# A change to a kernel

A Trainium2 kernel in raw Bass. Each change is traced through the code before it is run; then its result is given, and at the end why.

## The inputs

From the reference program:

~~~python
kernel_name = 'mk_adj_ffn_d1_adj_r2_1a37ab'
_drawn_inputs = setup_inputs
def setup_inputs(seed: int=0):
    np.random.seed(seed)
    _w = jnp.asarray
    def _rec_inputs():
        import jax
        import jax.numpy as jnp
        _gk = jax.random.key(seed)
        x = -0.0002422 + 1 * jax.random.normal(jax.random.fold_in(_gk, 1), (128, 128, 128), jnp.float32)
        _a = jax.random.bernoulli(jax.random.fold_in(_gk, 2), 0.125, (128, 128, 128))
        _a = jnp.logical_or(_a, jnp.swapaxes(_a, -1, -2))
        _a = jnp.logical_or(_a, jnp.eye(128, dtype=bool))
        adj = _a.astype(jnp.int32)
        return (x, adj)
    x, adj = _rec_inputs()
    def _L0_gnn_setup():
        import jax, jax.numpy as jnp
        import numpy as np
        NEG_INF = -9000000000000000.0
        LEAKY_SLOPE = 0.2
        key = jax.random.key(seed)
        k1, k2, k3, k4, k5, k6 = jax.random.split(key, 6)
        B, N, D = (256, 200, 128)
        hidden = jax.random.normal(k1, (B, N, D), dtype=jnp.float32)
        adj = jax.random.randint(k2, (B, N, N), 0, 5, dtype=jnp.int32)
        a0 = jax.random.normal(k3, (D,), dtype=jnp.float32)
        a1 = jax.random.normal(k4, (D,), dtype=jnp.float32)
        a2 = jax.random.normal(k5, (D,), dtype=jnp.float32)
        a3 = jax.random.normal(k6, (D,), dtype=jnp.float32)
        return {'hidden': hidden, 'adj': adj, 'a0': a0, 'a1': a1, 'a2': a2, 'a3': a3}
    _L0_gnn_all = _L0_gnn_setup()
    _L0_gnn_in = {k: v for k, v in _L0_gnn_all.items() if k in ('a0', 'a1', 'a2', 'a3')}
    del _L0_gnn_all
    def _L0_ffn_setup():
        import jax, jax.numpy as jnp
        import numpy as np
        D_MODEL = 128
        N_EXPERTS = 16
        HIDDEN = 256
        SCALE = 0.02
        key = jax.random.key(seed)
        ks = jax.random.split(key, 5)
        x = jax.random.normal(ks[0], (4, 4096, D_MODEL), dtype=jnp.float32)
        gate_w = jax.random.normal(ks[1], (D_MODEL, N_EXPERTS), dtype=jnp.float32) * SCALE
        gate_b = jnp.zeros((N_EXPERTS,), dtype=jnp.float32)
        w1 = jax.random.normal(ks[2], (N_EXPERTS, D_MODEL, HIDDEN), dtype=jnp.float32) * SCALE
        w2 = jax.random.normal(ks[3], (N_EXPERTS, D_MODEL, HIDDEN), dtype=jnp.float32) * SCALE
        w3 = jax.random.normal(ks[4], (N_EXPERTS, HIDDEN, D_MODEL), dtype=jnp.float32) * SCALE
        return {'x': x, 'gate_w': gate_w, 'gate_b': gate_b, 'w1': w1, 'w2': w2, 'w3': w3}
    _L0_ffn_all = _L0_ffn_setup()
    _L0_ffn_in = {k: v for k, v in _L0_ffn_all.items() if k in ('gate_w', 'gate_b', 'w1', 'w2', 'w3')}
    del _L0_ffn_all
    return {'x': x, 'adj': adj, 'L0_gnn_a0': _L0_gnn_in['a0'], 'L0_gnn_a1': _L0_gnn_in['a1'], 'L0_gnn_a2': _L0_gnn_in['a2'], 'L0_gnn_a3': _L0_gnn_in['a3'], 'L0_ffn_gate_w': _L0_ffn_in['gate_w'], 'L0_ffn_gate_b': _L0_ffn_in['gate_b'], 'L0_ffn_w1': _L0_ffn_in['w1'], 'L0_ffn_w2': _L0_ffn_in['w2'], 'L0_ffn_w3': _L0_ffn_in['w3']}
def setup_inputs(seed=0):
    import zlib
    import numpy as np
    out = dict(_drawn_inputs(seed))
    spreads = {'L0_ffn_gate_b': (0.0, 0.8)}
    factors = {'L0_ffn_gate_w': 8.0, 'L0_ffn_w1': 8.0, 'L0_ffn_w2': 8.0, 'L0_ffn_w3': 8.0}
    for name, (base, spread) in spreads.items():
        noise = np.random.default_rng([zlib.crc32(name.encode()), seed]).standard_normal(out[name].shape)
        drawn = base * np.exp(spread * noise) if base else spread * noise
        out[name] = jnp.asarray(drawn.astype(out[name].dtype))
    for name, factor in factors.items():
        out[name] = (out[name] * factor).astype(out[name].dtype)
    return out
~~~

## The kernel

This version passes the check below. Parts that the changes do not touch are left out, as marked.

~~~python
import concourse.bass as bass
from concourse import mybir
from contextlib import ExitStack
import math
def gnn_then_moe(nc: bass.Bass, x, adj, a0, a1, a2, a3, gate_w, gate_b, w1, w2, w3, out):
    f32, bf16, i32, u32, u16 = (mybir.dt.float32, mybir.dt.bfloat16, mybir.dt.int32, mybir.dt.uint32,
                                mybir.dt.uint16)
    ALU, ACT, AX = mybir.AluOpType, mybir.ActivationFunctionType, mybir.AxisListType.X
    ds = bass.ds
    P = 128
    B, N, D = x.shape
    E, _, H = w1.shape
    K = 4
    T = 4
    G = B // T
    C = T * D
    TOP = 2
    EPS = 1e-5
    SLOPE = 0.2
    NEG_INF = -9e15
    TOKENS = B * N
    HC = H // P
    ROW = D + 6
    ROW2 = ROW + D
    RSTD, SHIFT, G0, SLOT1, G1, DEST = range(D, ROW)
    GATE = [G0, G1]
    W2 = 2 * P
    EW = 2 * H + HC * D
    UNIT = 1024
    AREA = 18 * UNIT
    IDLE = AREA - 3 * W2
    ROWS = E // 2 * AREA
    UP = 2 * H
    S = 12
    SURE = (TOKENS - E * (W2 - 1)) // W2
    PAIRS = TOKENS // W2 - SURE
    TILES = SURE + E // 2 + PAIRS
    TURNS_EACH = TILES // S
    BITS = 18
    MARK = 1 << BITS
    NOWHERE = 1 << 26
    EARLY = G - 6
    EARLY_TURNS = (EARLY * T * P - E * (W2 - 1)) // W2 // S
    LAST = 5
    FREE = 3
    LISTS = 10
    PADS = LISTS + 7
    def spread(a, b):
        n, k = len(a) + len(b), len(a)
        return [a[(i + 1) * k // n - 1] if (i + 1) * k // n > i * k // n else b[i - i * k // n] for i in range(n)]
    wholes = [("whole", i) for i in range(SURE)]
    lones = [("lone", i) for i in range(E // 2)]
    mixed = [("mixed", i) for i in range(PAIRS)]
    first = EARLY_TURNS * S
    TILE = wholes[:first] + spread(mixed[:-LAST], spread(lones, wholes[first:])) + mixed[-LAST:]
    COPIES = [sum({"whole": 1, "lone": 0, "mixed": 2}[TILE[i][0]] for i in range(j % S, j + 1, S))
              for j in range(TILES)]
    HB, SB, XQ = 4, 6, 6
    T2 = 2 * T
    first_list = nc.dram_tensor("first_list", (ROWS, ROW), f32, kind="Internal").ap()
    second_list = nc.dram_tensor("second_list", (ROWS, ROW2), f32, kind="Internal").ap()
    x_v = x.rearrange("b n d -> n b d")
    adj_v = adj.rearrange("b n m -> n b m")
    table_row = nc.dram_tensor("table_row", (P, TOP), i32, kind="Internal").ap()
    out_rows = out.rearrange("b n d -> (b n) d")
    ctx = ExitStack()
    with ctx:
        def sb(name, shape, dt=f32):
            return ctx.enter_context(nc.sbuf_tensor(name, shape, dt))
        def pb(name, shape, dt=f32):
            return ctx.enter_context(nc.psum_tensor(name, shape, dt))
        def sem(name):
            return ctx.enter_context(nc.semaphore(name))
        X = sb("X", [P, XQ, C])
# ... lines 75 to 113 left out
        before = sb("before", [P, TOP * E], bf16)
# ... lines 115 to 180 left out
        TURNS = 4
        xin = sb("xin", [P, S, 2, ROW2])
# ... lines 183 to 186 left out
        bank = [pb(f"bank{i}", [P, 512]) for i in range(4)]
        psS = pb("psS", [P, T, K * D])
        psT, psE, psO, psL = bank
        psG = [psS[:, 0, :], psS[:, 1, :]]
        psU = [psS[:, 2, :], psS[:, 3, :]]
        psX = [psT[:, 0:W2], psT[:, W2:2 * W2]]
        psY = [psO, psE]
        s_const = sem("s_const")
        s_const2 = sem("s_const2")
        s_base = sem("s_base")
        s_small = sem("s_small")
        s_x = [sem(f"s_xg{i}") for i in range(XQ)]
        s_adj = [sem(f"s_adj{i}") for i in range(2)]
# ... lines 200 to 222 left out
        s_x1 = sem("s_x1")
        s_st2 = sem("s_st2")
        s_x1Tp = sem("s_x1Tp")
        s_x1T = sem("s_x1T")
        s_wmean = sem("s_wmean")
        s_gwc = sem("s_gwc")
        s_scaled = sem("s_scaled")
        s_L = sem("s_L")
        s_logit = sem("s_logit")
# ... lines 232 to 238 left out
        s_hit = sem("s_hit")
# ... lines 240 to 265 left out
        s_xn = [sem(f"s_xn{i}") for i in range(TURNS)]
# ... lines 267 to 273 left out
        s_y = [sem(f"s_y{i}") for i in range(TURNS)]
        s_z = [sem(f"s_z{i}") for i in range(S)]
        CONSTS = 11
        AT = 2 * T * E
        def stage_v(p):
            return stage[:, p, :].rearrange("p (t c) -> p t c", t=T)
        def stage_pair(j):
            return stage[:, ds(2 * j % SB, 2), :].rearrange("p a (t c) -> p (a t) c", t=T)
        def wait(eng, s, value):
            if not isinstance(value, int) or value > 0:
                eng.wait_ge(s, value)
# ... lines 285 to 289 left out
        LAST_LAG = 1
        def steps(body):
            for s in range(-1, G + LAST_LAG):
                body(s, lambda lag: 0 <= s - lag < G)
        def pair(s, lag):
            return (s - lag) // 2 if 0 < s - lag < G and (s - lag) % 2 else None
        def norms(s):
            return slice(0 if s + 1 < G else 1, 2 if 0 <= s - 4 < G else 1)
        def tiles(eng, body, ahead, r, turns=1, between=None):
            first, end = r * TILES, (r + 1) * TILES
            def fixed(j):
                body(j // S, j % S, lambda d: first <= j + d < end)
            at, last = first // S + turns, (end - 2) // S
            for j in range(first - ahead, at * S):
                fixed(j)
                if between:
                    between(j)
            with eng.Fori(at, last) as n:
                for u in range(S):
                    body(n, u, lambda d: True)
            for j in range(last * S, end + 1):
                fixed(j)
        def wait_in(eng, n, u, d):
            wait(eng, s_in[(u + d) % S], (n + (u + d) // S + 1) * 32)
        def done(eng, sems, n, u, d):
            wait(eng, sems[(u + d) % TURNS], n * (S // TURNS) + (u + d) // TURNS + 1)
        block = ctx.enter_context(nc.Block())
        @block.sync
        def _(sp):
# ... lines 319 to 352 left out
            def early_word(r, j):
                return sp.value_load(etable_i[0:1, ds(2 * j, 1)])
            def unit_word(r, i):
                return sp.value_load(table_i[0:1, ds(i, 1), r])
            def whole_word(r, j):
                return unit_word(r, 2 * j)
            def lone_word(r, e):
                return sp.value_load(lone_i[0:1, r, e:e + 1])
            def rows_of(word):
                return nc.s_assert_within(word & (MARK - 1), 0, ROWS - W2,
                                          skip_runtime_bounds_check_because="places lie in their area")
            def copy_weights(word, u, a):
                e = (word >> BITS) & (E - 1)
                sp.dma_start(we[:, u, a, :], wts[:, ds(e * EW, UP)]).then_inc(s_we[u], 16)
            LISTS = ((first_list, ROW), (second_list, ROW2))
# ... lines 368 to 431 left out
        def _(pool):
# ... lines 433 to 460 left out
            nc.gpsimd.memset(takensum[:, :], 0.0).then_inc(s_const, 1)
            def places_and_norms(g):
                wait(pool, s_scat[g % SB], g // SB * (T * 16))
                pool.wait_ge(s_sh, g + 6)
                nc.gpsimd.tensor_copy(stage_v(g % SB)[:, :, DEST].bitcast(i32), dest[:, ds(g * T, T)]
                                      ).then_inc(s_dest, 1)
                nc.gpsimd.tensor_copy(stage_v(g % SB)[:, :, RSTD:SHIFT + 1], norm[:, g % 2, 1, :, :]
                                      ).then_inc(s_dest, 1)
            def norms_of(s):
                ln, b = norms(s), s % 2
                wait(pool, s_st1, min(s + 2, G))
                wait(pool, s_st2, s - 3)
                nc.gpsimd.tensor_scalar(veps[:, b, ln, :], stats[:, b, ln, :, 2], 1.0 / D, EPS, ALU.mult, ALU.add
                                        ).then_inc(s_ve, 1)
                wait(pool, s_sh, s + 1)
                nc.gpsimd.tensor_scalar(negmean[:, ln, :], stats[:, b, ln, :, 1], -1.0, None, ALU.mult
                                        ).then_inc(s_neg, 1)
                pool.wait_ge(s_ve, s + 2)
                wait(pool, s_h, min(s, G))
                wait(pool, s_scaled, s - 5)
                wait(pool, s_dest, 2 * (s - 6) + 2)
                nc.gpsimd.tensor_tensor(norm[:, b, ln, :, 0], veps[:, b, ln, :], minus_half[:, ln, :],
                                        ALU.pow).then_inc(s_rs, 1)
                pool.wait_ge(s_rs, s + 2)
                pool.wait_ge(s_neg, s + 2)
                nc.gpsimd.tensor_tensor(norm[:, b, ln, :, 1], negmean[:, ln, :], norm[:, b, ln, :, 0], ALU.mult
                                        ).then_inc(s_sh, 1)
            def second_gate(j):
                grp = stage_pair(j)
                pool.wait_ge(s_g1, j + 1)
                nc.gpsimd.tensor_tensor(grp[:, :, G1], e2[:, j % 2, :], grp[:, :, G0], ALU.mult).then_inc(s_g2, 1)
            def send(g):
                pool.wait_ge(s_dest, 2 * g + 2)
                pool.wait_ge(s_slot, g // 2 + 1)
                pool.wait_ge(s_g2, g // 2 + 1)
                for t in range(T):
                    pool.indirect_dma_start(
                        first_list[:, :], bass.IndirectOffsetOnAxis(ap=slot[:, g % SB, t:t + 1], axis=0),
                        stage_v(g % SB)[:, t, :], None).then_inc(s_scat[g % SB], 16)
            def step(s, on):
                if on(5):
                    places_and_norms(s - 5)
                norms_of(s)
                if pair(s, 6) is not None:
                    second_gate(pair(s, 6))
                if on(7):
                    send(s - 7)
            def ratio(j):
                pool.wait_ge(s_gap, j + 1)
                wait(pool, s_g2, j - 1)
                nc.gpsimd.tensor_tensor(e2[:, j % 2, :], euler[:, :], gap[:, j % 2, :], ALU.pow).then_inc(s_e2p, 1)
            steps(step)
            places_and_norms(G - 4)
            norms_of(G + 1)
            second_gate(G // 2 - 3)
            send(G - 6)
            places_and_norms(G - 3)
            norms_of(G + 2)
            send(G - 5)
            places_and_norms(G - 2)
            norms_of(G + 3)
            places_and_norms(G - 1)
            def last_groups(j):
                if j == 0:
                    ratio(G // 2 - 2)
                if j == 3:
                    second_gate(G // 2 - 2)
                    send(G - 4)
                if j == 4:
                    send(G - 3)
                if j == 5:
                    ratio(G // 2 - 1)
                if j == 8:
                    second_gate(G // 2 - 1)
                    send(G - 2)
                if j == 9:
                    send(G - 1)
            def first_out(n, u, on):
# ... lines 539 to 564 left out
        def _(act):
            act.wait_ge(s_const, CONSTS)
            nc.scalar.activation(unused[:, :], minus_half[:, 0, :], ACT.Exp)
            def ratio(j):
                act.wait_ge(s_gap, j + 1)
                wait(act, s_g2, j - 1)
                nc.scalar.activation(e2[:, j % 2, :], gap[:, j % 2, :], ACT.Exp).then_inc(s_e2, 1)
            def weights(g):
                p = g % 2
                act.wait_ge(s_nm, g + 1)
                wait(act, s_rinv, g - 1)
                for t in range(T):
                    c = slice(t * D, (t + 1) * D)
                    last = nc.scalar.activation(prob[:, p, c], prob[:, p, c], ACT.Exp, bias=negmax[:, p, t:t + 1],
                                                accum_out=rowsum[:, p, t:t + 1])
                last.then_inc(s_prob, 1)
            def turned_weights(g):
                act.wait_ge(s_probTp, g + 1)
                wait(act, s_O, g)
                nc.scalar.activation(probT[:, :], psO[:, :], ACT.Copy).then_inc(s_probT, 1)
            def turned_rows(g):
                act.wait_ge(s_x1Tp, g + 1)
                wait(act, s_L, g)
                nc.scalar.activation(x1T[:, :], psE[:, :], ACT.Copy).then_inc(s_x1T, 1)
            def step(s, on):
                b = s % 2
                if on(0):
                    act.wait_ge(s_adj[s % 2], (s // 2 + 1) * 16)
                    wait(act, s_pen, s)
                    nc.scalar.activation(adjb, adjt[:, s % 2, :], ACT.Copy).then_inc(s_adjb, 1)
                if pair(s, 6) is not None:
                    ratio(pair(s, 6))
                if s == 0:
                    act.wait_ge(s_small, 6 * 16)
                if on(0):
                    act.wait_ge(s_hTp, s + 1)
                    wait(act, s_S, s - 1)
                    nc.scalar.activation(hT[:, s % 2, :], psT[:, :], ACT.Copy)
                    for k in range(K):
                        last = nc.scalar.activation(hTa[s % 2][:, k, :], psT[:, :], ACT.Copy, scale=acol[:, k:k + 1])
                    last.then_inc(s_hT, 1)
                if on(2):
                    weights(s - 2)
                if on(-1):
                    g = s + 1
                    act.wait_ge(s_sh, s + 2)
                    wait(act, s_O, g - HB + 1)
                    for t in range(T):
                        last = nc.scalar.activation(h[:, g % HB, t * D:(t + 1) * D], X[:, g % XQ, t * D:(t + 1) * D],
                                                    ACT.Identity, scale=norm[:, b, 0, t, 0:1],
                                                    bias=norm[:, b, 0, t, 1:2])
                    last.then_inc(s_h, 1)
                if on(2):
                    turned_weights(s - 2)
                if on(4):
                    turned_rows(s - 4)
            steps(step)
            ratio(G // 2 - 3)
            turned_rows(G - 3)
            weights(G - 1)
            turned_weights(G - 1)
            def tile(n, u, on):
                w = u % 2
                if on(0):
                    done(act, s_hid, n, u, -2)
                    done(act, s_G, n, u, 0)
                    nc.scalar.activation(silu[:, w, :], psG[w], ACT.Silu).then_inc(s_silu[u % TURNS], 1)
                if on(1):
                    done(act, s_U, n, u, -1)
                    done(act, s_xTp, n, u, 1)
                    nc.scalar.activation(xT[:, 1 - w, :], psX[1 - w][:, 0:W2], ACT.Copy
                                         ).then_inc(s_xT[(u + 1) % TURNS], 1)
            def pad(r, rows, width, e):
                row = act.value_load(padrow[0:1, r, e:e + 1], min_val=0, max_val=ROWS - P)
                act.dma_start(rows[ds(row, P), :], padding[:, 0, 0:width]).then_inc(s_padded[r], 16)
            def table_and_pads(j):
                if j == -1:
                    turned_rows(G - 2)
                if j == 1:
                    turned_rows(G - 1)
                if j == PADS:
                    act.wait_ge(s_pad, 2)
                    act.wait_ge(s_padrow, 1)
                if j == LISTS + 10:
                    act.wait_ge(s_tab, 1)
                    act.dma_start(table_row[:, :], table[:, :]).then_inc(s_tabw, 16)
                if j == LISTS + 13:
                    act.wait_ge(s_tabw, 16)
                    act.dma_start(table_i[:, :, :], table_row[:, :].rearrange("(o p) c -> o p c", o=1)
                                  ).then_inc(s_table, 16)
                for e in range(2 * (j - PADS), 2 * (j - PADS) + 2):
                    if 0 <= e < E:
                        pad(0, first_list, ROW, e)
                    if E <= e < 2 * E:
                        pad(1, second_list, ROW2, e - E)
            tiles(act, tile, 1, 0, 3, table_and_pads)
            tiles(act, tile, 1, 1)
        @block.vector
        def _(dve):
            v = nc.vector
            def constants():
                dve.wait_ge(s_const, CONSTS)
                for r in range(TOP):
                    v.tensor_scalar(sign[:, r, 0, :], odd[:, :], -2.0, 1.0, ALU.mult, ALU.add).then_inc(s_base, 1)
                v.scalar_tensor_tensor(up[:, :], odd[:, :], float(AREA // UNIT // 2 - 1), nine[:, :], ALU.mult, ALU.add
                                       ).then_inc(s_base, 1)
                dve.wait_ge(s_base, 3)
                for r in range(TOP):
                    v.tensor_tensor(base[:, r * E:(r + 1) * E], up[:, :], sign[:, r, 0, :], ALU.mult
                                    ).then_inc(s_base, 1)
                v.tensor_scalar(upr[:, :], up[:, :], float(UNIT), None, ALU.mult).then_inc(s_base, 1)
                dve.wait_ge(s_base, 6)
                for r in range(TOP):
                    v.scalar_tensor_tensor(fstart[:, r, :], odd[:, :], -float(P), upr[:, :], ALU.mult, ALU.add
                                           ).then_inc(s_base, 1)
                    v.tensor_copy(base[32:33, r * E:(r + 1) * E], odd[32:33, :])
                v.tensor_copy(unit[32:33, :], ones[32:33, :])
                for a in (1, 2):
                    v.tensor_copy(sign[:, :, a, :], sign[:, :, 0, :])
                v.tensor_copy(early[:, 1, :], zeroE[:, 0:E])
                v.tensor_copy(skip[:, 0, :], zeroE[:, :])
                v.tensor_copy(skip[:, 1, :], zeroE[:, :])
                v.tensor_scalar(mean[:, :], ident[:, :], 0.0, 1.0 / D, ALU.mult, ALU.add)
                v.tensor_copy(identb[:, :], ident[:, :]).then_inc(s_base, 1)
# ... lines 689 to 705 left out
            def two_stats(b, ln, t, rows):
                return v.bn_stats(stats[:, b, ln, t:t + 2, :].rearrange("p t c -> p (t c)"), rows)
            def early_list():
                dve.wait_ge(s_ecount, 1)
                dve.wait_ge(s_L, EARLY + 2)
                link(v.tensor_copy(ecount_i[:, :], psL[:, AT + T2 * TOP * E:AT + T2 * TOP * E + E]))
                link(v.tensor_scalar(efull_i[:, :], ecount_i[:, :], W2.bit_length() - 1, 1, ALU.arith_shift_right,
                                     ALU.logical_shift_left))
                link(v.tensor_copy(early[:, 0, :], efull_i[:, :]))
                v.tensor_copy(seq[:, :, 0:E], early[:, :, :])
                v.tensor_copy(skip[:, :, E:2 * E], early[:, :, :])
                link(v.tensor_tensor_scan(eupto[:, :], early[:, 0, :], zeroE[:, 0:E], 0.0, ALU.add, ALU.add))
                v.tensor_scalar(epast[:, :], eupto[:, :], tileno[:, 0:1], None, ALU.is_le)
                link(v.tensor_tensor(ebehind[:, :], eupto[:, :], early[:, 0, :], ALU.subtract))
                v.tensor_reduce(ewhich[:, :], epast[:, :], AX, ALU.add)
                link(v.tensor_scalar(ewithin[:, :], ebehind[:, :], -1.0, tileno[:, 0:1], ALU.mult, ALU.add))
                v.tensor_tensor(emine[:, :], entry[:, 0:E], ewhich[:, 0:1].to_broadcast([P, E]), ALU.is_equal)
                link(v.scalar_tensor_tensor(estep[:, :], ewithin[:, :], float(P), sign[:, 0, 0, :], ALU.mult, ALU.mult))
                link(v.tensor_tensor(eword[:, :], estep[:, :], place[:, 0, 0, :], ALU.add))
                link(v.tensor_tensor(emyword[:, :], emine[:, :], eword[:, :], ALU.mult))
                v.tensor_reduce(etable[:, :], emyword[:, :], AX, ALU.add).then_inc(s_etab, 1)
            def select(g):
                dve.wait_ge(s_S, g + 1)
                wait(dve, s_leaky, g)
                v.tensor_reduce(score.rearrange("p (t d) -> p t d", t=T),
                                psS[:, :, :].rearrange("p t (k d) -> p t d k", k=K), AX, ALU.max
                                ).then_inc(s_sel, 1)
            def inverse_sums(g):
                dve.wait_ge(s_prob, g + 1)
                v.reciprocal(rinv[:, g % 2, :], rowsum[:, g % 2, :]).then_inc(s_rinv, 1)
# ... lines 736 to 742 left out
            def leaky(g):
                dve.wait_ge(s_sel, g + 1)
                wait(dve, s_probTp, g - 1)
                v.scalar_tensor_tensor(prob[:, g % 2, :], score, SLOPE, score, ALU.mult, ALU.max
                                       ).then_inc(s_leaky, 1)
            def scale(g):
                dve.wait_ge(s_L, g + 1)
                dve.wait_ge(s_sh, g + 6)
                wait(dve, s_logit, g)
                v.tensor_tensor(scaled[:, :, :], psL[:, ds(g % 2 * T * E, T * E)].rearrange("p (t e) -> p t e", t=T),
                                norm[:, g % 2, 1, :, 0:1].to_broadcast([P, T, E]), ALU.mult).then_inc(s_scaled, 1)
            def negative_max(g):
                dve.wait_ge(s_leaky, g + 1)
                v.tensor_reduce(negmax[:, g % 2, :], prob[:, g % 2, :].rearrange("p (t d) -> p t d", t=T),
                                AX, ALU.max, negate=True).then_inc(s_nm, 1)
            def logits(g):
                dve.wait_ge(s_scaled, g + 1)
                wait(dve, s_bestix, g)
                v.tensor_tensor(logit[:, :, :], scaled[:, :, :],
                                gbias[:, :].unsqueeze(1).to_broadcast([P, T, E]), ALU.add).then_inc(s_logit, 1)
            def route(j):
                q, grp = j % 2, stage_pair(j)
                if j < G // 2 - 2:
                    dve.wait_ge(s_e2, j + 1)
                else:
                    dve.wait_ge(s_e2p, j + 1 - (G // 2 - 2))
                v.tensor_scalar(den[:, :], e2[:, q, :], 1.0, None, ALU.add).then_inc(s_den, 1)
                dve.wait_ge(s_cum, j + 1)
                dve.wait_ge(s_L, min(2 * j + 3, G))
                v.tensor_tensor(hit[:, :, :], psL[:, AT:AT + T2 * TOP * E].rearrange("p (t e) -> p t e", t=T2),
                                onehot[:, q, :, :], ALU.mult).then_inc(s_hit, 1)
                dve.wait_ge(s_tsum, j + 1)
                v.tensor_tensor(before[:, :], before[:, :], takensum[:, :], ALU.add).then_inc(s_before, 1)
                dve.wait_ge(s_den, j + 1)
                for g in (2 * j, 2 * j + 1):
                    wait(dve, s_scat[g % SB], g // SB * (T * 16))
                v.reciprocal(grp[:, :, G0], den[:, :]).then_inc(s_g1, 1)
                dve.wait_ge(s_hit, j + 1)
                with nc.allow_low_precision(reason="whole numbers under 2 ** 24"):
                    v.tensor_reduce(grp[:, :, SLOT1].bitcast(i32), hit[:, :, E:2 * E], AX, ALU.add,
                                    apply_absolute_value=True)
                    v.tensor_reduce(slot[:, ds(2 * j % SB, 2), :].rearrange("p a t -> p (a t)"),
                                    hit[:, :, 0:E], AX, ALU.add, apply_absolute_value=True).then_inc(s_slot, 1)
            def new_rows(g):
                dve.wait_ge(s_O, g + 1)
                dve.wait_ge(s_rinv, g + 1)
                wait(dve, s_scat[g % SB], g // SB * (T * 16))
                for t in range(T):
                    last = v.scalar_tensor_tensor(stage_v(g % SB)[:, t, 0:D], psO[:, t * D:(t + 1) * D],
                                                  rinv[:, g % 2, t:t + 1], X[:, g % XQ, t * D:(t + 1) * D],
                                                  ALU.mult, ALU.add)
                last.then_inc(s_x1, 1)
            def penalties(g):
                dve.wait_ge(s_adjb, g + 1)
                wait(dve, s_S, g - 1)
                for k in range(K):
                    last = v.tensor_scalar(pen[:, g % 2, k, :], adjb, float(k + 1), NEG_INF / SLOPE,
                                           ALU.not_equal, ALU.mult)
                last.then_inc(s_pen, 1)
            def second_stats(g):
                dve.wait_ge(s_x1, g + 1)
                wait(dve, s_sh, g + 4)
                for t in range(0, T, 2):
                    last = two_stats(g % 2, 1, t, stage_v(g % SB)[:, t:t + 2, 0:D].rearrange("p t d -> p d t"))
                last.then_inc(s_st2, 1)
            def top(g):
                h0 = g % 2
                dve.wait_ge(s_logit, g + 1)
                wait(dve, s_oh, g // 2)
                for t in range(T):
                    last = v.max(best[:, h0 * T + t, :], logit[:, t, :])
                last.then_inc(s_best, 1)
                dve.wait_ge(s_best, g + 1)
                for t in range(T):
                    last = v.max_index(bestix[:, h0 * T + t, :], best[:, h0 * T + t, :], logit[:, t, :])
                last.then_inc(s_bestix, 1)
            def choices(j):
                q = j % 2
                v.tensor_tensor(gap[:, q, :], best[:, :, 1], best[:, :, 0], ALU.subtract).then_inc(s_gap, 1)
                dve.wait_ge(s_bestix, 2 * j + 2)
                for r in range(TOP):
                    last = v.tensor_tensor(onehot[:, q, :, r * E:(r + 1) * E],
                                           eiota[:, :].unsqueeze(1).to_broadcast([P, T2, E]),
                                           bestix[:, :, r:r + 1].to_broadcast([P, T2, E]), ALU.is_equal)
                last.then_inc(s_oh, 1)
                dve.wait_ge(s_oh, j + 1)
                wait(dve, s_before, j)
                v.tensor_reduce(takensum[:, :], onehot[:, q, :, :].rearrange("p t e -> p e t"), AX, ALU.add
                                ).then_inc(s_tsum, 1)
            def early_words():
                dve.wait_ge(s_etabT, 1)
                v.tensor_copy(etable_i[:, :], psT[0:1, P:2 * P]).then_inc(s_etable, 1)
            def step(s, on):
                if s == 0:
                    constants()
                if s == G:
                    early_list()
                if on(2):
                    select(s - 2)
                if on(3):
                    inverse_sums(s - 3)
                if on(-1):
                    first_stats(s + 1)
                if on(2):
                    leaky(s - 2)
                if on(5):
                    scale(s - 5)
                if on(2):
                    negative_max(s - 2)
                if on(5):
                    logits(s - 5)
                if pair(s, 6) is not None:
                    route(pair(s, 6))
                if on(3):
                    new_rows(s - 3)
                if on(0):
                    penalties(s)
                if on(3):
                    second_stats(s - 3)
                if s == G:
                    early_words()
                if on(5):
                    top(s - 5)
                if pair(s, 5) is not None:
                    choices(pair(s, 5))
                if s == 2:
                    dve.wait_ge(s_small, 6 * 16)
                    dve.wait_ge(s_wmean, 1)
                    v.tensor_tensor(gwc[:, :], gwt[:, :], psL[:, 0:E], ALU.subtract).then_inc(s_gwc, 1)
                if s == 3:
                    places()
            steps(step)
            select(G - 1)
            inverse_sums(G - 2)
            leaky(G - 1)
            scale(G - 4)
            negative_max(G - 1)
            logits(G - 4)
            new_rows(G - 2)
            second_stats(G - 2)
            route(G // 2 - 3)
            top(G - 4)
            def last_groups(j):
                if j == -2:
                    inverse_sums(G - 1)
                    new_rows(G - 1)
                    second_stats(G - 1)
                if j == -1:
                    scale(G - 3)
                    logits(G - 3)
                    top(G - 3)
                if j == 0:
                    choices(G // 2 - 2)
                if j == 1:
                    scale(G - 2)
                    logits(G - 2)
                if j == 2:
                    route(G // 2 - 2)
                if j == 3:
                    top(G - 2)
                if j == 4:
                    scale(G - 1)
                    logits(G - 1)
                    top(G - 1)
                if j == 5:
                    choices(G // 2 - 1)
                if j == 7:
                    route(G // 2 - 1)
                if j == LISTS - 1:
                    dve.wait_ge(s_count, 1)
                    v.tensor_copy(count[:, :, :], total)
                    v.tensor_copy(count_i[:, :, :], total).then_inc(s_counted, 1)
                if j >= LISTS:
                    lists(j - LISTS - 2)
# ... lines 917 to 969 left out
            def tile(r, n, u, on):
                w = u % 2
                if on(0):
                    done(dve, s_Y, n, u, -2)
                    done(dve, s_U, n, u, 0)
                    done(dve, s_silu, n, u, 0)
                    v.tensor_tensor(hid[:, w, :], silu[:, w, :], psU[w], ALU.mult).then_inc(s_hid[u % TURNS], 1)
                if on(2) and r == 0:
                    k = (u + 2) % S
                    wait_in(dve, n, u, 2)
                    for t in range(2):
                        last = v.tensor_scalar(xin[:, k, t, ROW:ROW2], xin[:, k, t, 0:D], xin[:, k, t, RSTD:RSTD + 1],
                                               xin[:, k, t, SHIFT:SHIFT + 1], ALU.mult, ALU.add)
                    last.then_inc(s_xn[k % TURNS], 1)
                if on(-1):
                    k = (u - 1) % S
                    done(dve, s_Y, n, u, -1)
                    for t in range(2):
                        at = xin[:, k, t, 0:D]
                        last = v.scalar_tensor_tensor(at, psY[1 - w][:, t * D:(t + 1) * D],
                                                      xin[:, k, t, GATE[r]:GATE[r] + 1], at, ALU.mult, ALU.add)
                    last.then_inc(s_y[k % TURNS], 1)
            tiles(dve, lambda n, u, on: tile(0, n, u, on), 2, 0, 2, last_groups)
            tiles(dve, lambda n, u, on: tile(1, n, u, on), 2, 1)
        @block.tensor
        def _(pe):
            mm = nc.tensor.matmul
            pe.wait_ge(s_const, CONSTS)
            def step(s, on):
                def turn_rows():
                    pe.wait_ge(s_h, s + 1)
                    wait(pe, s_hT, s)
                    for t in range(T):
                        last = nc.tensor.transpose(psT[:, t * D:(t + 1) * D], h[:, s % HB, t * D:(t + 1) * D],
                                                   ident[:, :])
                    last.then_inc(s_hTp, 1)
                if on(0) and s != 1:
                    turn_rows()
                if s == 0:
                    pe.wait_ge(s_small, 6 * 16)
                    pe.wait_ge(s_base, 9)
                    mm(psL[:, 0:E], mean[:, :], gwt[:, :], start=True, stop=True).then_inc(s_wmean, 1)
                if on(1):
                    g = s - 1
                    pe.wait_ge(s_hT, g + 1)
                    wait(pe, s_sel, g)
                    for t in range(T):
                        if s == 1 and t == T // 2:
                            turn_rows()
                        mm(psS[:, t, :], hT[:, g % 2, t * D:(t + 1) * D], hTa[g % 2][:, :, t * D:(t + 1) * D],
                           start=True, stop=False)
                    pe.wait_ge(s_pen, g + 1)
                    for t in range(T):
                        last = mm(psS[:, t, :], identb[:, :], pen[:, g % 2, :, t * D:(t + 1) * D],
                                  start=False, stop=True)
                    last.then_inc(s_S, 1)
                if s == G:
                    pe.wait_ge(s_etab, 1)
                    mm(psT[0:1, P:2 * P], etable[:, 0:1], ident[:, :], start=True, stop=True).then_inc(s_etabT, 1)
                if on(2):
                    turn_weights(s - 2)
                if on(4):
                    turn_new_rows(s - 4)
                if on(2):
                    weighted_sums(s - 2)
                if pair(s, 5) is not None:
                    places_taken(pair(s, 5))
                if on(4):
                    gates(s - 4)
            def turn_weights(g):
                pe.wait_ge(s_prob, g + 1)
                wait(pe, s_x1, g)
                for t in range(T):
                    last = nc.tensor.transpose(psO[:, t * D:(t + 1) * D], prob[:, g % 2, t * D:(t + 1) * D],
                                               ident[:, :])
                last.then_inc(s_probTp, 1)
            def turn_new_rows(g):
                pe.wait_ge(s_x1, g + 1)
                wait(pe, s_x1T, g)
                for t in range(T):
                    last = nc.tensor.transpose(psE[:, t * D:(t + 1) * D], stage_v(g % SB)[:, t, 0:D], ident[:, :])
                last.then_inc(s_x1Tp, 1)
            def weighted_sums(g):
                pe.wait_ge(s_probT, g + 1)
                for t in range(T):
                    c = slice(t * D, (t + 1) * D)
                    last = mm(psO[:, c], probT[:, c], h[:, g % HB, c], start=True, stop=True)
                last.then_inc(s_O, 1)
            def places_taken(j):
                pe.wait_ge(s_oh, j + 1)
                wait(pe, s_before, j)
                wait(pe, s_hit, j)
                LE = TOP * E
                at = psL[:, AT:AT + T2 * LE].rearrange("p (t e) -> p t e", e=LE)
                oh = onehot[:, j % 2, :, :]
                mm(at, unit[:, :], base[:, :].unsqueeze(1).to_broadcast([P, T2, LE]), start=True, stop=False)
                mm(at, lower[:, :], oh, start=False, stop=False)
                for t in range(T2 - 1):
                    n = T2 - 1 - t
                    mm(at[:, t + 1:, :], ones[:, :], oh[:, t:t + 1, :].to_broadcast([P, n, LE]),
                       start=False, stop=False)
                mm(at, ones[:, :], before[:, :].unsqueeze(1).to_broadcast([P, T2, LE]), start=False, stop=True
                   ).then_inc(s_cum, 1)
            def gates(g):
                pe.wait_ge(s_x1T, g + 1)
                pe.wait_ge(s_gwc, 1)
                wait(pe, s_scaled, g)
                wait(pe, s_hit, max(g - 1, 0) // 2)
                if g + 5 == EARLY + 6:
                    pe.wait_ge(s_before, EARLY // 2)
                    at = AT + T2 * TOP * E
                    mm(psL[:, at:at + E], ones[:, :], before[:, 0:E], start=True, stop=True).then_inc(s_ecount, 1)
                for t in range(T):
                    c = (g % 2 * T + t) * E
                    last = mm(psL[:, c:c + E], x1T[:, t * D:(t + 1) * D], gwc[:, :], start=True, stop=True)
                last.then_inc(s_L, 1)
            steps(step)
            turn_new_rows(G - 3)
            turn_weights(G - 1)
            weighted_sums(G - 1)
            turn_new_rows(G - 2)
            def last_groups(j):
                if j == -1:
                    gates(G - 3)
                if j == 0:
                    turn_new_rows(G - 1)
                if j == 1:
                    places_taken(G // 2 - 2)
                    gates(G - 2)
                    pe.wait_ge(s_x1T, G)
                if j == 3:
                    gates(G - 1)
                if j == 6:
                    places_taken(G // 2 - 1)
                if j == LISTS - 2:
                    pe.wait_ge(s_before, G // 2)
                    pe.wait_ge(s_hit, G // 2)
                    mm(psL[:, 0:TOP * E], ones[:, :], before[:, :], start=True, stop=True).then_inc(s_count, 1)
            def expert(word):
                return (word >> BITS) & (E - 1)
            def experts_early(r, j):
                return [expert(pe.value_load(etable_i[0:1, ds(2 * j, 1)]))] * 2
            def experts_whole(r, j):
                return [expert(pe.value_load(table_i[0:1, ds(2 * j, 1), r]))] * 2
# ... lines 1114 to 1133 left out
            def tile(r, n, u, weights, experts, ahead=True):
                w = u % 2
                if weights:
                    done(pe, s_hid, n, u, -2)
                    done(pe, s_xT, n, u, 0)
                    parts = weights()
                    for half, out, s_out in ((0, psG[w], s_G), (1, psU[w], s_U)):
                        for at, rows in parts:
                            for c in range(HC):
                                last = mm(out[:, c * W2 + rows.start:c * W2 + rows.stop],
                                          at[:, half * H + c * P:half * H + (c + 1) * P], xT[:, w, rows],
                                          start=True, stop=True)
                        last.then_inc(s_out[u % TURNS], 1)
                if experts:
                    e = experts()
                if ahead:
                    k = (u + 1) % S
                    if weights:
                        done(pe, s_xT, n, u, -1)
                    if r == 0:
                        done(pe, s_xn, n, u, 1)
                    wait_in(pe, n, u, 1)
                    for t in range(2):
                        last = nc.tensor.transpose(psX[1 - w][:, t * P:(t + 1) * P], xin[:, k, t, ROW:ROW2],
                                                   ident[:, :])
                    last.then_inc(s_xTp[k % TURNS], 1)
                if experts:
                    k = (u - 1) % S
                    done(pe, s_y, n, u, -3)
                    done(pe, s_hid, n, u, -1)
                    for t in range(2):
                        for c in range(HC):
                            at = c * W2 + t * P
                            last = mm(psY[1 - w][:, t * D:(t + 1) * D], hid[:, 1 - w, at:at + P],
                                      wts[:, ds(e[t] * EW + (UP + c * D), D)],
                                      start=(c == 0), stop=(c == HC - 1))
                    last.then_inc(s_Y[k % TURNS], 1)
            def tile_at(r, j):
                tile(r, r * TURNS_EACH + j // S, j % S,
# ... lines 1173 to 1188 left out
_INS = ['x', 'adj', 'L0_gnn_a0', 'L0_gnn_a1', 'L0_gnn_a2', 'L0_gnn_a3', 'L0_ffn_gate_w', 'L0_ffn_gate_b',
        'L0_ffn_w1', 'L0_ffn_w2', 'L0_ffn_w3']
_OUTS = [((128, 128, 128), 'float32')]
def kernel(**inputs):
# ... lines 1193 to 1198 left out
    for name in _INS:
        a = _np.ascontiguousarray(inputs[name])
        arrays[f"in_{name}_dram"] = a
        args.append(nc.dram_tensor(f"in_{name}_dram", a.shape, _mybir.dt.from_np(a.dtype), kind="ExternalInput").ap())
    for i, (shape, dtype) in enumerate(_OUTS):
        dt = _mybir.dt.from_np(_np.dtype(dtype))
        args.append(nc.dram_tensor(f"out_{i}_dram", shape, dt, kind="ExternalOutput").ap())
# ... lines 1206 to 1210 left out
~~~

## The check

Each version is built for the chip and then run in the instruction-level simulator with its race detector on. The run must end, and the outputs must be finite and agree with the reference within bounds. A version can fail by a data race, a semaphore race, a deadlock, NaN or inf, wrong values, a read of memory that it has not written, or a refusal by the build. The simulator fills memory that was never written with NaN and refuses most reads of bytes that still belong to an earlier tile.

## Change 1, to the kernel above

~~~diff
--- before.py
+++ after.py
@@ -43,8 +43,8 @@
     EARLY_TURNS = (EARLY * T * P - E * (W2 - 1)) // W2 // S
     LAST = 5
     FREE = 3
-    LISTS = 10
-    PADS = LISTS + 7
+    LISTS = 12
+    PADS = LISTS + 5
     def spread(a, b):
         n, k = len(a) + len(b), len(a)
         return [a[(i + 1) * k // n - 1] if (i + 1) * k // n > i * k // n else b[i - i * k // n] for i in range(n)]
@@ -190,7 +190,7 @@
         psG = [psS[:, 0, :], psS[:, 1, :]]
         psU = [psS[:, 2, :], psS[:, 3, :]]
         psX = [psT[:, 0:W2], psT[:, W2:2 * W2]]
-        psY = [psO, psE]
+        psY = [psO[:, 0:W2], psO[:, W2:2 * W2]]
         s_const = sem("s_const")
         s_const2 = sem("s_const2")
         s_base = sem("s_base")
@@ -512,24 +512,23 @@
             steps(step)
             places_and_norms(G - 4)
             norms_of(G + 1)
+            places_and_norms(G - 3)
+            norms_of(G + 2)
+            places_and_norms(G - 2)
             second_gate(G // 2 - 3)
             send(G - 6)
-            places_and_norms(G - 3)
-            norms_of(G + 2)
-            send(G - 5)
-            places_and_norms(G - 2)
             norms_of(G + 3)
             places_and_norms(G - 1)
+            send(G - 5)
             def last_groups(j):
-                if j == 0:
+                if j == 1:
                     ratio(G // 2 - 2)
-                if j == 3:
+                if j == 5:
+                    ratio(G // 2 - 1)
                     second_gate(G // 2 - 2)
                     send(G - 4)
-                if j == 4:
+                if j == 6:
                     send(G - 3)
-                if j == 5:
-                    ratio(G // 2 - 1)
                 if j == 8:
                     second_gate(G // 2 - 1)
                     send(G - 2)
@@ -619,11 +618,8 @@
                 if on(4):
                     turned_rows(s - 4)
             steps(step)
-            ratio(G // 2 - 3)
             turned_rows(G - 3)
-            weights(G - 1)
-            turned_weights(G - 1)
-            def tile(n, u, on):
+            def tile(r, n, u, on):
                 w = u % 2
                 if on(0):
                     done(act, s_hid, n, u, -2)
@@ -634,21 +630,33 @@
                     done(act, s_xTp, n, u, 1)
                     nc.scalar.activation(xT[:, 1 - w, :], psX[1 - w][:, 0:W2], ACT.Copy
                                          ).then_inc(s_xT[(u + 1) % TURNS], 1)
+                if on(2) and r == 0:
+                    k = (u + 2) % S
+                    wait_in(act, n, u, 2)
+                    for t in range(2):
+                        last = nc.scalar.activation(xin[:, k, t, ROW:ROW2], xin[:, k, t, 0:D], ACT.Identity,
+                                                    scale=xin[:, k, t, RSTD:RSTD + 1], bias=xin[:, k, t, SHIFT:SHIFT + 1])
+                    last.then_inc(s_xn[k % TURNS], 1)
             def pad(r, rows, width, e):
                 row = act.value_load(padrow[0:1, r, e:e + 1], min_val=0, max_val=ROWS - P)
                 act.dma_start(rows[ds(row, P), :], padding[:, 0, 0:width]).then_inc(s_padded[r], 16)
             def table_and_pads(j):
+                if j == -2:
+                    weights(G - 1)
+                    ratio(G // 2 - 3)
                 if j == -1:
+                    turned_weights(G - 1)
+                if j == 0:
                     turned_rows(G - 2)
-                if j == 1:
+                if j == 3:
                     turned_rows(G - 1)
                 if j == PADS:
                     act.wait_ge(s_pad, 2)
                     act.wait_ge(s_padrow, 1)
-                if j == LISTS + 10:
+                if j == LISTS + 9:
                     act.wait_ge(s_tab, 1)
                     act.dma_start(table_row[:, :], table[:, :]).then_inc(s_tabw, 16)
-                if j == LISTS + 13:
+                if j == LISTS + 12:
                     act.wait_ge(s_tabw, 16)
                     act.dma_start(table_i[:, :, :], table_row[:, :].rearrange("(o p) c -> o p c", o=1)
                                   ).then_inc(s_table, 16)
@@ -657,8 +665,8 @@
                         pad(0, first_list, ROW, e)
                     if E <= e < 2 * E:
                         pad(1, second_list, ROW2, e - E)
-            tiles(act, tile, 1, 0, 3, table_and_pads)
-            tiles(act, tile, 1, 1)
+            tiles(act, lambda n, u, on: tile(0, n, u, on), 2, 0, 3, table_and_pads)
+            tiles(act, lambda n, u, on: tile(1, n, u, on), 1, 1)
         @block.vector
         def _(dve):
             v = nc.vector
@@ -835,8 +843,6 @@
             def step(s, on):
                 if s == 0:
                     constants()
-                if s == G:
-                    early_list()
                 if on(2):
                     select(s - 2)
                 if on(3):
@@ -849,11 +855,14 @@
                     scale(s - 5)
                 if on(2):
                     negative_max(s - 2)
+                if s == G:
+                    new_rows(s - 3)
+                    early_list()
                 if on(5):
                     logits(s - 5)
                 if pair(s, 6) is not None:
                     route(pair(s, 6))
-                if on(3):
+                if on(3) and s < G:
                     new_rows(s - 3)
                 if on(0):
                     penalties(s)
@@ -861,9 +870,9 @@
                     second_stats(s - 3)
                 if s == G:
                     early_words()
-                if on(5):
+                if on(5) and s < G:
                     top(s - 5)
-                if pair(s, 5) is not None:
+                if pair(s, 5) is not None and s < G:
                     choices(pair(s, 5))
                 if s == 2:
                     dve.wait_ge(s_small, 6 * 16)
@@ -875,38 +884,41 @@
             select(G - 1)
             inverse_sums(G - 2)
             leaky(G - 1)
-            scale(G - 4)
             negative_max(G - 1)
-            logits(G - 4)
             new_rows(G - 2)
-            second_stats(G - 2)
-            route(G // 2 - 3)
-            top(G - 4)
+            top(G - 5)
+            choices(G // 2 - 3)
             def last_groups(j):
-                if j == -2:
+                if j == -1:
+                    second_stats(G - 2)
+                    scale(G - 4)
+                    logits(G - 4)
+                    route(G // 2 - 3)
+                if j == 0:
                     inverse_sums(G - 1)
                     new_rows(G - 1)
+                    top(G - 4)
+                if j == 1:
                     second_stats(G - 1)
-                if j == -1:
                     scale(G - 3)
                     logits(G - 3)
+                if j == 2:
                     top(G - 3)
-                if j == 0:
                     choices(G // 2 - 2)
-                if j == 1:
+                if j == 3:
                     scale(G - 2)
                     logits(G - 2)
-                if j == 2:
+                if j == 4:
+                    top(G - 2)
+                if j == 5:
                     route(G // 2 - 2)
-                if j == 3:
-                    top(G - 2)
-                if j == 4:
+                if j == 6:
                     scale(G - 1)
                     logits(G - 1)
+                if j == 7:
                     top(G - 1)
-                if j == 5:
                     choices(G // 2 - 1)
-                if j == 7:
+                if j == 9:
                     route(G // 2 - 1)
                 if j == LISTS - 1:
                     dve.wait_ge(s_count, 1)
@@ -974,13 +986,6 @@
                     done(dve, s_U, n, u, 0)
                     done(dve, s_silu, n, u, 0)
                     v.tensor_tensor(hid[:, w, :], silu[:, w, :], psU[w], ALU.mult).then_inc(s_hid[u % TURNS], 1)
-                if on(2) and r == 0:
-                    k = (u + 2) % S
-                    wait_in(dve, n, u, 2)
-                    for t in range(2):
-                        last = v.tensor_scalar(xin[:, k, t, ROW:ROW2], xin[:, k, t, 0:D], xin[:, k, t, RSTD:RSTD + 1],
-                                               xin[:, k, t, SHIFT:SHIFT + 1], ALU.mult, ALU.add)
-                    last.then_inc(s_xn[k % TURNS], 1)
                 if on(-1):
                     k = (u - 1) % S
                     done(dve, s_Y, n, u, -1)
@@ -989,8 +994,8 @@
                         last = v.scalar_tensor_tensor(at, psY[1 - w][:, t * D:(t + 1) * D],
                                                       xin[:, k, t, GATE[r]:GATE[r] + 1], at, ALU.mult, ALU.add)
                     last.then_inc(s_y[k % TURNS], 1)
-            tiles(dve, lambda n, u, on: tile(0, n, u, on), 2, 0, 2, last_groups)
-            tiles(dve, lambda n, u, on: tile(1, n, u, on), 2, 1)
+            tiles(dve, lambda n, u, on: tile(0, n, u, on), 1, 0, 2, last_groups)
+            tiles(dve, lambda n, u, on: tile(1, n, u, on), 1, 1)
         @block.tensor
         def _(pe):
             mm = nc.tensor.matmul
@@ -1032,7 +1037,7 @@
                     turn_new_rows(s - 4)
                 if on(2):
                     weighted_sums(s - 2)
-                if pair(s, 5) is not None:
+                if pair(s, 5) is not None and s < G:
                     places_taken(pair(s, 5))
                 if on(4):
                     gates(s - 4)
@@ -1085,21 +1090,24 @@
                 last.then_inc(s_L, 1)
             steps(step)
             turn_new_rows(G - 3)
-            turn_weights(G - 1)
-            weighted_sums(G - 1)
-            turn_new_rows(G - 2)
             def last_groups(j):
                 if j == -1:
+                    turn_weights(G - 1)
+                if j == 0:
+                    weighted_sums(G - 1)
+                    turn_new_rows(G - 2)
+                    pe.wait_ge(s_scaled, G - 3)
+                    places_taken(G // 2 - 3)
                     gates(G - 3)
-                if j == 0:
+                    pe.wait_ge(s_x1, G)
+                if j == 1:
                     turn_new_rows(G - 1)
-                if j == 1:
+                if j == 3:
                     places_taken(G // 2 - 2)
                     gates(G - 2)
-                    pe.wait_ge(s_x1T, G)
-                if j == 3:
+                if j == 6:
                     gates(G - 1)
-                if j == 6:
+                if j == 8:
                     places_taken(G // 2 - 1)
                 if j == LISTS - 2:
                     pe.wait_ge(s_before, G // 2)
@@ -1159,7 +1167,7 @@
                     last.then_inc(s_xTp[k % TURNS], 1)
                 if experts:
                     k = (u - 1) % S
-                    done(pe, s_y, n, u, -3)
+                    done(pe, s_y, n, u, -2)
                     done(pe, s_hid, n, u, -1)
                     for t in range(2):
                         for c in range(HC):
~~~

### Trace

1. Hunks in order.
   - `LISTS` 10→12, `PADS` stays 17.
   - `psY` becomes two halves of bank psO.
   - Pool tail: places, norms, gates and sends reordered; `ratio(14)` at j=1, `ratio(15)` at j=5.
   - ACT tail: `weights(31)` and `ratio(13)` at j=-2, `turned_weights(31)` at j=-1, `turned_rows` at j=0 and 3. ACT takes over xn (xin columns ROW:ROW2, s_xn) with ahead 2. Table DMAs move to j=21 and 24.
   - DVE step 32: `new_rows(29)` and `early_list` come after `scale(27)`; `top(27)` and `choices(13)` are deferred. DVE tail is respread, xn removed, ahead 1.
   - PE: `places_taken(13)` leaves step 32, tail respread, `wait s_x1T` replaced by `wait s_x1`. The s_y wait goes from lag -3 to -2.

2. Constants: G=32, S=12, TURNS=4, SURE=48, PAIRS=16, TILES=72, EARLY=26, EARLY_TURNS=3. Pass 0 fixed trips: DVE j=-1..23, ACT j=-2..35.

3. psY halves share one bank. Can PE write Y(u-1) while DVE reads Y(u-2)? PE has `done(pe, s_y, n, u, -2)`, so the last read of Y(u-2) is complete. DVE reads Y(u-1) only after `done(dve, s_Y, n, u, -1)`. The strict alternation keeps the two engines apart, as the Trainium skill's PSUM page requires per bank and quadrant. Each half's start/stop group closes before the next opens, so clearing the bank's written-bits harms nothing.

4. First Y into psO: PE tile(1) writes Y(0). Group 31 uses psO through `turn_weights(31)` (j=-1), `weighted_sums(31)` (j=0) and DVE `new_rows(31)`. PE ends j=0 with `pe.wait_ge(s_x1, G)`, which covers that read. The removed `wait s_x1T` guarded psE against Y. psE now carries only row transposes, guarded by `wait(pe, s_x1T, g)`.

5. `early_list` after `scale(27)`: s_scaled=28 could release `gates(28)` into psL while DVE copies ecount from it. In PE step 32, `pe.wait_ge(s_etab, 1)` stands before `gates(28)`, and s_etab comes from the end of `early_list`. No overlap. `early_list` itself needs s_ecount and s_L≥28, both from PE step 31. `new_rows(29)` needs s_O≥30, also step 31, and s_scat[5]≥256 from send(23) at Pool step 30.

6. psL in the tail.
   - PE j=0: s_scaled≥29 precedes `places_taken(13)`, so `scale(28)` has read. s_oh≥14 comes from `choices(13)` before the DVE tiles. `gates(29)` waits s_hit≥14, after the hit read in `route(13)`. `route(13)` waits s_cum≥14 and s_L≥29.
   - PE j=3: `places_taken(14)` waits s_oh≥15, from DVE j=2, after `scale(29)` at j=1. `gates(30)` follows; `scale(30)` needs s_L≥31 and `route(14)` needs s_L≥31.
   - PE j=6: `gates(31)` waits s_scaled≥31 and s_hit≥15 (DVE j=5).
   - PE j=8: `places_taken(15)` waits s_oh≥16 (DVE j=7, after `scale(31)`).
   - PE j=10: the count waits s_hit≥16 (DVE j=9); DVE reads at j=11 after s_count. Every pair is ordered.

7. Is there a cycle around j=-1 and 0? DVE j=-1 `route(13)` waits for PE j=0, after PE tile(0). PE tile(0) needs xT(0) and xn(1) from ACT tile(-1), then `weighted_sums(31)` needs probT 32 from ACT j=-1, which needs `turn_weights(31)` at PE j=-1. That needs s_prob 32 (ACT j=-2) and s_x1≥31 (`new_rows(30)`, before the DVE tiles). PE's s_x1≥32 waits for DVE j=0, whose tile(0) needs U(0) and silu(0), both already reachable. No cycle. ACT j=0 needs s_x1Tp≥31 and s_L≥30 (PE j=0); ACT j=3 needs s_L≥31 (PE j=3).

8. ACT stops at j=-2 on tile 0's load before `weights(31)`. Does the load need later work? Early tiles use the first 26 groups. send(25) is at Pool step 32; its g2≥13 comes from `second_gate(12)` at step 31. Etable comes from DVE step 32, which needs PE step 32. PE there needs ACT step 32. The loader's exact waits are left out; the printed chain is free of ACT j=-2.

9. Pool tail. `norms_of(33)` needs s_st2≥30 (DVE step 32) and s_scaled≥28. `norms_of(34)` needs s_st2≥31 and s_scaled≥29, both in DVE j=-1 before `route(13)`. `second_gate(13)` waits for that route. `norms_of(35)` needs s_st2≥32 and s_scaled≥30, in DVE j=1. `second_stats(31)` needs s_sh≥35, given by `norms_of(33)`; `scale(29)` needs the same; `scale(30)` needs 36, from `norms_of(34)`. `scale(31)` at j=6 needs 37, from `norms_of(35)`. norm[0] is overwritten only after scaled≥29 and dest≥58, so its readers are done. Stage slots: places(30) waits s_scat[0]≥320, send(24); places(31) waits s_scat[1]≥320, send(25). Both were sent in the steps.

10. Pool `ratio(15)` at j=5 waits s_gap≥16 from DVE j=7. Can DVE need Pool meanwhile? `route(14)` at DVE j=5 needs s_e2p≥1, from Pool j=1. `ratio(14)` there waits for gap 15 at DVE j=2. `second_gate(15)` at Pool j=8 waits for DVE j=9, and `route(15)` needs s_e2p≥2, already given at Pool j=5. Work through j=9 touches xin tiles up to 11, first uses of the 12 slots, so no output is awaited. e2[1] reuse: `wait(pool, s_g2, 14)` covers `second_gate(13)`. No cycle.

11. logit and best buffers: `logits(28)` needs bestix≥28, `top(27)` before the tiles. Each later `logits(g)` follows `top(g-1)`: 28 at j=0, 29 at j=2, 30 at j=4. `top(28)` needs oh≥14 from `choices(13)`; `top(30)` needs oh≥15 from j=2.

12. xn on ACT: it reads RSTD and SHIFT after `wait_in(act, n, u, 2)`, with fp32 [P,1] scale and bias, a legal ACTIVATE form. xn(0) is at j=-2; the last, xn(71), at j=69. PE waits s_xn before transposing. DVE no longer waits for the load, but its y write follows s_Y, and PE had waited for load and s_xn. An output after s_y therefore sees the ACT write too.

13. psS reuse: PE tile(0) overwrites psS read by `select(31)`. xT(0) follows ACT `weights(31)`, which waited s_nm≥32, after `select(31)` and `leaky(31)`. Closed.

14. The lists. DVE calls `lists(j - LISTS - 2)` for j≤23, so k now ends at 9, formerly 11. ACT at j=17 can count on `lists(3)`, formerly 5, and at j=21 on `lists(7)`, formerly 8. ACT holds silu(18) while it waits at j=17, so a producer of s_pad or s_padrow in a later list step would hang; likewise s_tab at 21. `lists` is left out, so the printed lines show no fault. ACT pads end at j=32, inside 35, and the table read at j=24 precedes tile 36. The `LISTS` tuple in the sync block is local to it.

15. Weighing: banks and tail waits close. The riskiest new access is the PE write of the second half of psO beside DVE's read, closed by `done(pe, s_y, n, u, -2)`. What remains is a possible hang or lost list step in the unseen `lists`. The forecast is a pass.

Verdict before the run: it passes the check (chance of passing: 77 in 100).

### Result

The version passed the check. It also gave the right result on a Trainium2 chip.

## Why change 1 passed

A near version failed with a data race:

~~~text
PsumBankConflict: PSUM bank conflict (core 0): PE WRITE(bank3) and the earlier DVE READ(bank3) both use PSUM bank 3, partitions 0-31, and nothing orders them: the earlier instruction is DVE instruction #964 and engine PE is only synchronized with DVE instructions through #960.
Prior Instruction I-9526 : DVE TensorTensor wait:S[s_logit]>=28 out=[dt.float32@scaled_set:[[64, 128], [1, 64]]] in=[dt.float32@bank3_set:[[512, 128], [1, 64]], dt.float32@norm_set+8:[[32, 128], [2, 4], [0, 16]]] op=AluOpType.mult  update:S[s_scaled]++1
[cut]
~~~

From that version to this one:

~~~diff
--- before.py
+++ after.py
@@ -1097,4 +1097,5 @@
                     weighted_sums(G - 1)
                     turn_new_rows(G - 2)
+                    pe.wait_ge(s_scaled, G - 3)
                     places_taken(G // 2 - 3)
                     gates(G - 3)
~~~

The place most easily broken is PE's `places_taken(G // 2 - 3)`, call 13 with G = 32. It writes the `AT` region of `psL`, while DVE's `scale(28)` reads other columns of the same bank. `places_taken(13)` itself waits for s_oh ≥ 14, s_before ≥ 13 and s_hit ≥ 13. The 14th s_oh increment comes from `choices(13)`, which DVE issues before its tiles, whereas `scale(28)` follows only in `last_groups(-1)`. None of those three waits therefore covers that read. `gates(29)` does wait for s_scaled ≥ 29, but it stands after the write.

The near version lacks only `pe.wait_ge(s_scaled, G - 3)`. Its message names a DVE TensorTensor waiting `S[s_logit]>=28`, with `norm_set` as input and `S[s_scaled]++1` as update. That is `scale(28)`, the 29th increment. PE was synchronized through DVE #960, and the read is #964. The PE instruction is not named; likely it is the first matmul of `places_taken(13)`. The added wait for 29 requires exactly that read to finish.

It adds no cycle: `scale(28)` needs s_L ≥ 29 from `gates(28)` and s_sh ≥ 34 from `norms_of(32)`, both inside the steps. The deciding rule, no two engines in one PSUM bank and quadrant unordered, comes from the message and the Trainium skill's PSUM page; disjoint columns do not help.

The trace in hindsight. The forecast was right. Step 6 decided it: "s_scaled≥29 precedes `places_taken(13)`, so `scale(28)` has read", and it noted that s_oh ≥ 14 comes from `choices(13)` before the tiles. The near version's race confirms that this wait is needed. Steps 8 and 14 rested on left-out lines, the loader's waits and `lists`; the pass settles that no hang arises there in this run. Step 15 ranked the two halves of psO as the riskiest access; that pair does close, but the near run shows the psL order to be the tight one. One order was not examined: PE's first transpose into psT against DVE's `early_words` read, now that ACT produces xn. It likely rests on the left-out loader waits.

To carry over. When a PSUM write or an engine's read of the same bank is moved to another place in the program, recheck which semaphore value covers that read. A wait on a later write (`gates`), or on a result issued before the read (`choices`), does not order the earlier write.
